# A change to a kernel

A Trainium2 kernel in raw Bass. Each change is traced through the code before it is run; then its result is given, and at the end why.

## The inputs

From the reference program:

~~~python
kernel_name = 'mk_hybrid_d2_jaxref_r4_c755e7'
~~~

The reference program's inputs, by name, type and shape:

~~~text
L0_attn_a_x: float32 [4, 1024, 256]
L0_attn_a_ln_g: float32 [256]
L0_attn_a_ln_b: float32 [256]
L0_attn_a_W_in: float32 [256, 1024]
L0_attn_a_conv_w: float32 [512, 1, 4]
L0_attn_a_conv_b: float32 [512]
L0_attn_a_W_xproj: float32 [512, 48]
L0_attn_a_W_dt: float32 [16, 512]
L0_attn_a_b_dt: float32 [512]
L0_attn_a_A_log: float32 [512, 16]
L0_attn_a_D: float32 [512]
L0_attn_a_W_out: float32 [512, 256]
L0_attn_b_w: float32 [256]
L0_attn_b_u: float32 [256]
L0_attn_b_rk: float32 [256]
L0_attn_b_rv: float32 [256]
L0_attn_b_rr: float32 [256]
L0_attn_b_crk: float32 [256]
L0_attn_b_crr: float32 [256]
L0_attn_b_Wk: float32 [256, 256]
L0_attn_b_Wv: float32 [256, 256]
L0_attn_b_Wr: float32 [256, 256]
L0_attn_b_Wck: float32 [1024, 256]
L0_attn_b_Wcv: float32 [256, 1024]
L0_attn_b_Wcr: float32 [256, 256]
L0_attn_b_ln1_g: float32 [256]
L0_attn_b_ln1_b: float32 [256]
L0_attn_b_ln2_g: float32 [256]
L0_attn_b_ln2_b: float32 [256]
L0_ffn_W_router: float32 [8, 256]
L0_ffn_b_router: float32 [8]
L0_ffn_experts_inter: float32 [8, 256, 1024]
L0_ffn_experts_out: float32 [8, 1024, 256]
L1_attn_a_A_log: float32 [256, 16]
L1_attn_a_D_param: float32 [256]
L1_attn_a_W_delta: float32 [256, 256]
L1_attn_a_b_delta: float32 [256]
L1_attn_a_W_B: float32 [256, 16]
L1_attn_a_W_C: float32 [256, 16]
L1_attn_a_W_router: float32 [256, 4]
L1_attn_a_Wg: float32 [4, 256, 512]
L1_attn_a_Wu: float32 [4, 256, 512]
L1_attn_a_Wd: float32 [4, 512, 256]
L1_attn_a_wn_exp: float32 [4, 512]
L1_attn_a_norm_w: float32 [256]
L1_attn_b_wq: float32 [256, 64]
L1_attn_b_bq: float32 [64]
L1_attn_b_wqc: float32 [64, 128]
L1_attn_b_bqc: float32 [128]
L1_attn_b_wqr: float32 [256, 128]
L1_attn_b_bqr: float32 [128]
L1_attn_b_wkv: float32 [256, 64]
L1_attn_b_bkv: float32 [64]
L1_attn_b_wkr: float32 [256, 128]
L1_attn_b_bkr: float32 [128]
L1_attn_b_wkc: float32 [64, 128]
L1_attn_b_bkc: float32 [128]
L1_attn_b_wv: float32 [64, 256]
L1_attn_b_bv: float32 [256]
L1_attn_b_wo: float32 [256, 256]
L1_attn_b_bo: float32 [256]
L1_ffn_Wr: float32 [256, 16]
L1_ffn_Wg: float32 [16, 256, 128]
L1_ffn_Wu: float32 [16, 256, 128]
L1_ffn_Wd: float32 [16, 128, 256]
L1_ffn_Sg: float32 [256, 256]
L1_ffn_Su: float32 [256, 256]
L1_ffn_Sd: float32 [256, 256]
~~~

## The kernel

This version passes the check below. Parts that the changes do not touch are left out, as marked.

~~~python
# ... lines 1 to 3 stand in the diff
from concourse import mybir
F32, BF16, I32 = mybir.dt.float32, mybir.dt.bfloat16, mybir.dt.int32
ACT, ALU, AX = mybir.ActivationFunctionType, mybir.AluOpType, mybir.AxisListType
P = 128
NB, L, D = 4, 1024, 256
T_ALL = NB * L
NT = T_ALL // P
DT = D // P
CH = 512
NC = T_ALL // CH
TPC = CH // P
CPB = L // CH
LN_EPS = 1e-5
BAR_B_MAX, H_MAX = 10.0, 10000.0
class Engine:
# ... lines 19 to 21 left out
    def did(self, inst):
        self.n += 1
        inst.then_inc(self.sem, 1)
        return (self.sem, self.n)
    def wait(self, *marks):
        for m in marks:
            if m is None:
                continue
            if type(m) is list:
                self.wait(*m)
                continue
            sem, value = m
            if self.seen.get(sem.name, 0) < value:
                self.e.wait_ge(sem, value)
                self.seen[sem.name] = value
    def own(self):
        return (self.sem, self.n)
# ... lines 39 to 41 left out
        self.V = Engine(nc.vector, "vector", stack, nc)
        self.S = Engine(nc.scalar, "scalar", stack, nc)
        self.G = Engine(nc.gpsimd, "gpsimd", stack, nc)
        self.T = Engine(nc.tensor, "tensor", stack, nc)
# ... lines 46 to 61 left out
class Memory:
    def __init__(self, K):
        self.K, self.stack = K, ExitStack()
        K.stage += 1
        self.tag = f"s{K.stage}_"
    def sb(self, name, shape, dt=F32):
        return self.stack.enter_context(self.K.nc.sbuf_tensor(self.tag + name, shape, dt))
    def ps(self, name, shape, dt=F32):
        return self.stack.enter_context(self.K.nc.psum_tensor(self.tag + name, shape, dt))
    def free(self):
        self.K.barrier()
        self.stack.close()
def mid(ap, n):
    p, c = ap.shape
    return ap.unsqueeze(1).to_broadcast([p, n, c])
# ... lines 77 to 83 stand in the diff
    for i in range(n):
        V.did(V.e.bn_stats(st[:, i, :], src[:, i, :]))
    V.wait(V.own())
    for i in range(n):
# ... lines 88 to 186 stand in the diff
    V.wait(V.did(V.e.tensor_copy(dst[0:96, :], src[0:96, :])))
    V.did(V.e.tensor_tensor(rest[32:64, :], src[32:64, :], dst[32:64, :], ALU.subtract))
    V.wait(V.did(V.e.tensor_tensor(rest[64:96, :], src[64:96, :], dst[64:96, :], ALU.subtract)))
    V.did(V.e.tensor_copy(dst[32:64, :], rest[32:64, :]))
    V.wait(V.did(V.e.tensor_copy(dst[64:96, :], rest[64:96, :])))
    V.wait(V.did(V.e.tensor_tensor(rest[64:96, :], rest[64:96, :], dst[64:96, :], ALU.subtract)))
    return V.did(V.e.tensor_copy(dst[64:96, :], rest[64:96, :]))
def mamba_stage(K, W):
    V, S, G, T, Q = K.V, K.S, K.G, K.T, K.Q
    X = K.X
    DI, NS, R = 512, 16, 16
    ND = DI // P
    M = Memory(K)
    ln_buffers(M, TPC)
    w_in = M.sb("w_in", [P, DT, 2 * DI])
    w_bc = M.sb("w_bc", [P, ND, 3, 2 * NS])
# ... lines 203 to 207 left out
    A = M.sb("A", [P, ND, NS])
    sel = M.sb("selectors", [96, 32, P], BF16)
    loads = [
# ... lines 211 to 216 left out
        K.dma(Q, A[:], W["L0_attn_a_A_log"].rearrange("(k p) n -> p k n", p=P), "weights"),
        K.dma(Q, sel[:], W["const_selectors"], "weights"),
# ... lines 219 to 223 left out
    S.wait(S.did(S.e.activation(A[:], A[:], ACT.Exp)))
    V.wait(S.own())
    a_ready = V.did(V.e.tensor_scalar(A[:], A[:], -1.0, None, ALU.mult))
    for e in (V, S, G, T):
        e.wait(loaded, a_ready)
    sc = Scan(K, M, ND, NS)
    xn = M.sb("xn", [P, TPC, D])
# ... lines 231 to 236 left out
    dtu = [M.sb(f"dtu{i}", [P, ND, CH]) for i in range(2)]
    BC3 = [M.sb(f"BC3_{i}", [96, CH], BF16) for i in range(2)]
    rest = M.sb("bc_rest", [96, CH])
    dtr = M.sb("dt_rank", [R, CH])
    fp = M.ps("front", [P, CH])
    st = {"bank": None, "chunk_done": [None, None], "hT_free": None, "ready": [None, None],
          "hist": None}
# ... lines 244 to 258 stand in the diff
            for i in range(TPC):
                T.did(T.e.transpose(fp[:, i * P:(i + 1) * P], xn[:, i, k * P:(k + 1) * P], K.ident[:]))
            made = T.own()
            yield
            S.wait(made, st["hT_free"])
            st["bank"] = S.did(S.e.activation(hT[:, k, :], fp[:], ACT.Identity,
                                              bias=lnv[:, k, 1:2], scale=lnv[:, k, 0:1]))
            yield
        hT_ready = st["bank"]
        V.wait(st["hist"])
        if c % CPB:
            hist = V.did(V.e.tensor_copy(uraw[:, :, 0:3], uraw[:, :, CH:CH + 3]))
        else:
            hist = V.did(V.e.memset(uraw[:, :, 0:3], 0.0))
        for e in range(2 * ND):
            T.wait(hT_ready, st["bank"])
            for k in range(DT):
                T.did(T.e.matmul(fp[:], w_in[:, k, e * P:(e + 1) * P], hT[:, k, :],
                                 start=k == 0, stop=k == DT - 1))
            made = T.own()
            yield
            S.wait(made, hist, st["chunk_done"][r])
            to = uraw[:, e, 3:3 + CH] if e < ND else zs[r][:, e - ND, :]
            st["bank"] = S.did(S.e.activation(to, fp[:], ACT.Copy))
            if e == ND - 1:
                u_ready = st["bank"]
# ... lines 285 to 287 left out
            d = e - ND
            V.wait(u_ready, st["u_free"] if "u_free" in st else None)
            V.wait(V.did(V.e.tensor_scalar(cv[:, d, :], uraw[:, d, 0:CH], vec[:, d, 0:1], vec[:, d, 4:5],
                                           ALU.mult, ALU.add)))
            for t in range(1, 4):
                V.wait(V.did(V.e.scalar_tensor_tensor(cv[:, d, :], uraw[:, d, t:t + CH], vec[:, d, t:t + 1],
                                                      cv[:, d, :], ALU.mult, ALU.add)))
# ... lines 295 to 301 stand in the diff
        yield
        yield
        T.wait(S.own(), st["bank"])
        for k in range(ND):
            T.did(T.e.matmul(fp[0:96, :], w_bc[:, k, :, :].rearrange("p a b -> p (a b)"), u[r][:, k, :],
                             start=k == 0, stop=k == ND - 1))
        made = T.own()
        yield
        split_done = split3(K, fp, BC3[r], rest, [made, st["chunk_done"][r]])
        yield
        T.wait(split_done)
        for k in range(ND):
            T.did(T.e.matmul(fp[0:R, :], w_dtr[:, k, :], u[r][:, k, :], start=k == 0, stop=k == ND - 1))
        made = T.own()
        yield
        S.wait(made)
        st["bank"] = S.did(S.e.activation(dtr[:], fp[0:R, :], ACT.Copy))
        yield
        ab = cv
        for d in range(ND):
            T.wait(st["bank"])
            T.did(T.e.matmul(fp[:], w_dt[:, d * P:(d + 1) * P], dtr[:], start=True, stop=True))
            made = T.own()
            yield
            S.wait(made, st["u_free"])
            S.did(S.e.activation(ab[:, d, :], fp[:], ACT.Abs, bias=vec[:, d, 5:6]))
            V.wait(S.own())
            relu = V.did(V.e.tensor_scalar(dt[r][:, d, :], fp[:], vec[:, d, 5:6], 0.0, ALU.add, ALU.max))
            st["bank"] = [S.own(), relu]
            yield
        S.wait(S.own())
        S.wait(S.did(S.e.activation(ab[:], ab[:], ACT.Exp, scale=-1.0)))
        S.did(S.e.activation(ab[:], ab[:], ACT.Ln, bias=1.0))
        yield
        yield
        V.wait(S.own(), V.own())
        made = V.did(V.e.tensor_tensor(dt[r][:], dt[r][:], ab[:], ALU.add))
        st["u_free"] = made
# ... lines 340 to 368 stand in the diff
SLOTS = SLOT_TILES * P
ZERO_ROW = SLOTS
DROPPED = 1 << 20
def prepare_tiles(K, M, c, xn, xT, bank, wait, have_ln=True):
    V, S, T = K.V, K.S, K.T
    ready = wait
    if have_ln:
        tiles = slice(TPC * c, TPC * (c + 1))
        ready = layernorm_tiles(K, M, K.X[:, tiles, :], xn, TPC, wait)
    marks = []
    for k in range(DT):
        T.wait(ready, bank.free)
        for i in range(TPC):
            T.did(T.e.transpose(bank.ap[:, i * P:(i + 1) * P], xn[:, i, k * P:(k + 1) * P], K.ident[:]))
        S.wait(T.own(), wait)
        bank.free = S.did(S.e.activation(xT[:, k, :], bank.ap[:], ACT.Copy))
        marks.append(bank.free)
    return ready, marks
# ... lines 387 to 389 left out
class Routing:
    def __init__(self, K, M, E, capacity=None):
        self.K, self.M, self.E, self.cap = K, M, E, capacity
# ... lines 393 to 413 left out
    def run(self, made, bias=None, normalise=False):
        K, E = self.K, self.E
        V, S, T = K.V, K.S, K.T
# ... lines 417 to 422 left out
        V.wait(made)
        if bias is not None:
            v(V.e.tensor_tensor(p[:], self.logits[:], mid(bias, NT), ALU.add))
        else:
            v(V.e.tensor_copy(p[:], self.logits[:]))
        v(V.e.tensor_reduce(red[:], p[:], AX.X, ALU.max))
# ... lines 429 to 431 left out
        v(V.e.tensor_reduce(red[:], p[:], AX.X, ALU.add))
# ... lines 433 to 436 left out
        for i in range(2):
            v(V.e.tensor_reduce(self.w[i][:], a[:], AX.X, ALU.max))
            v(V.e.tensor_tensor(b[:], a[:], last(self.w[i][:], E), ALU.is_equal))
            v(V.e.tensor_tensor(b[:], b[:], mid(self.rev[:], NT), ALU.mult))
            v(V.e.tensor_reduce(red[:], b[:], AX.X, ALU.max))
# ... lines 442 to 450 left out
        T.did(T.e.matmul(self.within[:].rearrange("p t e -> p (t e)"), K.before[:],
# ... lines 452 to 461 left out
        if self.cap is None:
            v(V.e.tensor_scalar(self.keep[:], mid(K.iota[:, 0:NT], E), float(P), None, ALU.mult))
            v(V.e.tensor_tensor(count[:], last(self.cum[:, :, NT - 1], NT), self.keep[:], ALU.is_gt))
            v(V.e.tensor_reduce(self.nt[:], count[:], AX.X, ALU.add))
# ... lines 466 to 506 left out
    def scatter(self, rows, routed):
        K, G = self.K, self.K.G
        G.wait(routed, K.sorted_read)
        for t in range(NT):
            for i in range(2):
                done = K.count(G.e.indirect_dma_start(
# ... lines 513 to 515 left out
    def combine(self, stored, into, ring=4):
        K, V, G = self.K, self.K.V, self.K.G
# ... lines 518 to 520 left out
        for t in range(NT):
# ... lines 522 to 528 left out
            V.wait(arrived, K.x_ready)
# ... lines 530 to 534 left out
def moe0_stage(K, W):
    V, S, G, T, Q = K.V, K.S, K.G, K.T, K.Q
    E, I = 8, 1024
# ... lines 538 to 540 left out
    M = Memory(K)
    ln_buffers(M, TPC)
    R = Routing(K, M, E, CAP)
    wr = M.sb("w_router", [P, DT, E])
    rb = M.sb("b_router", [P, E])
    xn = M.sb("xn", [P, NT, D])
# ... lines 547 to 563 left out
    for c in range(NC):
        r = c % 2
        _, marks = prepare_tiles(K, M, c, xn[:, TPC * c:TPC * (c + 1), :], xT[r], tbank[r], [used[r], K.x_ready])
# ... lines 567 to 604 left out
    for e in range(E):
# ... lines 606 to 622 left out
        h_ready = [S.own(), V.own()]
# ... lines 624 to 627 left out
        T.wait(h_ready)
# ... lines 629 to 646 left out
    K.sorted_read = [rows_here[0], rows_here[1]]
    R.combine(out_stored, K.X)
    K.x_ready = V.own()
    M.free()
def do(E, issue, *marks):
    E.wait(*marks)
    return E.did(issue())
# ... lines 654 to 666 left out
        self.ln, self.done = ln, None
        self.xn, self.hh, self.xa, self.mx, self.pp, self.aa, self.m0 = xn, hh, xa, mx, pp, aa, m0
        self.k, self.v, self.sr, self.kw, self.ea, self.eb, self.rr = k, v, sr, kw, ea, eb, rr
        self.d1, self.scr = d1, scr
def rwkv_stage(K, W):
    V, S, G, T, Q = K.V, K.S, K.G, K.T, K.Q
    X = K.X
# ... lines 674 to 676 left out
    M = Memory(K)
# ... lines 678 to 696 left out
    def lane(i):
# ... lines 698 to 701 left out
        ln = tuple(M.sb(f"l{i}_{n}", sh) for n, sh in (("st", [P, TPC, 6]), ("mv", [P, TPC, 2]),
# ... lines 703 to 709 left out
    def bank(kind):
        turn[kind] += 1
        return {"t": tb, "p": pb, "k": kb, "o": ob}[kind][turn[kind] % 2]
    def to_channels(src, dst, gain, bias, ready, free):
        marks = []
        for k in range(DT):
            f = bank("t")
            T.wait(ready, f.free)
# ... lines 718 to 733 left out
    carry = {n: [M.sb(f"carry_{n}{i}", [P, DT, 1]) for i in range(2)] for n in ("xa", "mx", "rr", "pp", "aa", "xb")}
# ... lines 735 to 740 left out
    def chunk(c):
        b = lanes[c % 2]
        x4 = X[:, TPC * c:TPC * (c + 1), :]
        first = c % CPB == 0
        for e in (V, S, G, T):
            e.wait(b.done)
        xn_ready = layernorm_tiles(K, b, x4, b.xn, TPC, K.x_ready)
        yield
        h_ready = layernorm_tiles(K, b, b.xn, b.hh, TPC, xn_ready)
# ... lines 750 to 756 left out
        for kind, dst in (("k", b.k), ("v", b.v), ("r", b.sr)):
# ... lines 758 to 795 left out
        pp = do(V, lambda: V.e.tensor_tensor(b.pp[:, :, 1:], b.eb[:], b.mx[:, :, 1:], ALU.add), ln_r, col)
# ... lines 797 to 819 left out
        gated = do(V, lambda: V.e.tensor_tensor(b.rr[:], b.rr[:], b.sr[:], ALU.mult), y, sr)
        yield
        for i in range(0, TPC, 2):
            f = bank("t")
            T.wait(gated, f.free)
# ... lines 825 to 828 left out
            x1 = f.free = do(V, lambda: V.e.tensor_tensor(
# ... lines 830 to 832 left out
        h_ready = layernorm_tiles(K, b, b.xn, b.hh, TPC, x1)
# ... lines 834 to 851 left out
        for i in range(TPC):
# ... lines 853 to 857 left out
            c_made = T.own()
# ... lines 859 to 867 left out
        b.done = [V.own(), S.own(), G.own(), T.own()]
    run_lanes(chunk, NC, 14)
    K.x_ready = V.own()
    M.free()
def expert_tiles(K, M, R, E, F, w_gu, w_d, routed, scattered, rms=False):
    V, S, G, T, Q = K.V, K.S, K.G, K.T, K.Q
# ... lines 874 to 876 left out
    RING = 4
# ... lines 878 to 885 left out
    rs = [M.sb(f"inverse_rms{i}", [P, 1]) for i in range(4)]
# ... lines 887 to 901 left out
    def load(j):
        Q.wait(rows_free[j % RING])
        rows_here[j] = K.dma(Q, rows[j % RING][:], K.sorted_in[j * P:(j + 1) * P, :], f"rows{j % RING}")
    def transpose(j):
        b = tb[j % len(tb)]
        T.wait(rows_here[j], b.free)
        for k in range(DT):
            T.did(T.e.transpose(b.ap[:, k * P:(k + 1) * P], rows[j % RING][:, k * P:(k + 1) * P], K.ident[:]))
        rows_free[j % RING] = T.own()
        b.free = xT_ready[j] = do(S, lambda: S.e.activation(
            xT[j % 2][:], b.ap[:, 0:DT * P].rearrange("p (k q) -> p k q", k=DT), ACT.Copy), T.own(), xT_free[j % 2])
    def up(j):
# ... lines 914 to 916 left out
        for at in range(0, 2 * F, CH):
            n = min(CH, 2 * F)
            for k in range(DT):
                T.did(T.e.matmul(b.ap[:, at:at + n], xT[j % 2][:, k, :],
                                 gu_flat[:, bass.ds(expert[j] * (DT * 2 * F) + (k * 2 * F + at), n)],
                                 start=k == 0, stop=k == DT - 1))
        xT_free[j % 2] = T.own()
        gate = do(S, lambda: S.e.activation(act[j % 2][:], b.ap[:, 0:F], ACT.Silu), T.own(), mid_ready.get(j - 2))
        b.free = mid_ready[j] = do(V, lambda: V.e.tensor_tensor(
            mid_[j % 2][:], act[j % 2][:], b.ap[:, F:2 * F], ALU.mult), gate, mid_free[j % 2], rs_ready.get(j - 2))
        if rms:
            s4 = ss[j % 4]
            sqd = do(S, lambda: S.e.activation(sq[:], mid_[j % 2][:], ACT.Square, accum_out=s4[:]),
                     mid_ready[j], rs_ready.get(j - 4), S.own())
            ve = do(V, lambda: V.e.tensor_scalar(s4[:], s4[:], 1.0 / F, 1e-6, ALU.mult, ALU.add), sqd)
            rs_ready[j] = do(G, lambda: G.e.tensor_tensor(rs[j % 4][:], s4[:], K.neghalf[:, 0:1], ALU.pow),
                             ve, stored_mark.get(j - 4))
    stored_mark = {}
    def turn(j):
        b = hb[j % len(hb)]
        T.wait(mid_ready[j], b.free)
        for k in range(FK):
            T.did(T.e.transpose(b.ap[:, k * P:(k + 1) * P], mid_[j % 2][:, k * P:(k + 1) * P], K.ident[:]))
# ... lines 940 to 942 left out
    def down(j):
        b = ob[j % len(ob)]
        T.wait(midT_ready[j], b.free)
        for k in range(FK):
            T.did(T.e.matmul(b.ap[:, 0:D], midT[j % 2][:, k, :],
                             d_flat[:, bass.ds(expert[j] * (FK * D) + k * D, D)], start=k == 0, stop=k == FK - 1))
        midT_free[j % 2] = T.own()
        o = out[j % RING]
        if rms:
            b.free = do(S, lambda: S.e.activation(o[:], b.ap[:, 0:D], ACT.Copy, scale=rs[j % 4][:]),
                        T.own(), stored[j % RING], rs_ready[j])
        else:
            b.free = do(S, lambda: S.e.activation(o[:], b.ap[:, 0:D], ACT.Copy), T.own(), stored[j % RING])
        stored_mark[j] = b.free
        Q.wait(b.free)
        stored[j % RING] = K.dma(Q, K.sorted_out[j * P:(j + 1) * P, :], o[:], f"store{j % RING}")
    for j in range(RING - 1):
        load(j)
    for i in range(n_tiles + 3):
# ... lines 962 to 969 left out
        if i + RING - 1 < n_tiles:
            load(i + RING - 1)
    K.sorted_read = [rows_here[j] for j in range(n_tiles - RING, n_tiles)]
    return stored
def ssm1_stage(K, W):
    V, S, G, T, Q = K.V, K.S, K.G, K.T, K.Q
    X, E, F, NS = K.X, 4, 512, 16
    M = Memory(K)
    R = Routing(K, M, E)
    y_rows = M.sb("y_rows", [P, NT, D])
    norm_w = M.sb("norm_w", [P, D])
    M0, M = M, Memory(K)
    ln_buffers(M, TPC)
    w_delta = M.sb("w_delta", [P, DT, D])
    w_bc = M.sb("w_bc", [P, DT, 3, 2 * NS])
    w_router = M.sb("w_router", [P, DT, E])
    vec = M.sb("ssm_vectors", [P, DT, 2])
    A = M.sb("A", [P, DT, NS])
    sel = M.sb("selectors", [96, 32, P], BF16)
    K.dma(Q, w_delta[:], W["L1_attn_a_W_delta"].rearrange("(k p) e -> p k e", p=P), "weights")
    K.dma(Q, w_router[:], W["L1_attn_a_W_router"].rearrange("(k p) e -> p k e", p=P), "weights")
    for j in range(3):
        K.dma(Q, w_bc[:, :, j, 0:NS], W["L1_attn_a_W_B"].rearrange("(k p) e -> p k e", p=P), "weights")
        K.dma(Q, w_bc[:, :, j, NS:], W["L1_attn_a_W_C"].rearrange("(k p) e -> p k e", p=P), "weights")
    K.dma(Q, vec[:], W["ssm_vectors"], "weights")
    K.dma(Q, A[:], W["L1_attn_a_A_log"].rearrange("(k p) n -> p k n", p=P), "weights")
    K.dma(Q, norm_w[:], W["L1_norm_w"], "weights")
    loaded = K.dma(Q, sel[:], W["const_selectors"], "weights")
    S.wait(loaded)
    V.wait(S.did(S.e.activation(A[:], A[:], ACT.Exp)))
    a_ready = V.did(V.e.tensor_scalar(A[:], A[:], -1.0, None, ALU.mult))
    for e in (V, S, G, T):
        e.wait(loaded, a_ready)
    sc = Scan(K, M, DT, NS)
    xn = M.sb("xn", [P, TPC, D])
    xT = [M.sb(f"xT{i}", [P, DT, CH]) for i in range(2)]
    dt = [M.sb(f"dt{i}", [P, DT, CH]) for i in range(2)]
    dtu = [M.sb(f"dtu{i}", [P, DT, CH]) for i in range(2)]
    BC3 = [M.sb(f"BC3_{i}", [96, CH], BF16) for i in range(2)]
    y = [M.sb(f"y{i}", [P, DT, CH]) for i in range(2)]
    rest, ab = M.sb("bc_rest", [96, CH]), M.sb("softplus", [P, DT, CH])
    stat = M.sb("stat", [P, 4])
    small = M.sb("bound", [1, 8])
# ... lines 1013 to 1027 stand in the diff
            for i in range(TPC):
                T.did(T.e.transpose(fp[:, i * P:(i + 1) * P], xn[:, i, k * P:(k + 1) * P], K.ident[:]))
            st["xn_free"] = made = T.own()
            yield
            st["bank"] = do(S, lambda: S.e.activation(xT[r][:, k, :], fp[:], ACT.Copy), made, st["done"][r])
            yield
        x_here = st["bank"]
        T.wait(x_here)
        for k in range(DT):
            T.did(T.e.matmul(fp[0:96, :], w_bc[:, k, :, :].rearrange("p a b -> p (a b)"), xT[r][:, k, :],
                             start=k == 0, stop=k == DT - 1))
        made = T.own()
        yield
        max_b = do(V, lambda: V.e.tensor_reduce(stat[0:NS, 2:3], fp[0:NS, :], AX.X, ALU.max,
                                                apply_absolute_value=True), made, V.own(), st.get("stat_read"))
        st["bank"] = split_done = split3(K, fp, BC3[r], rest, [made, st["done"][r], V.own()])
        yield
        for d in range(DT):
            T.wait(st["bank"])
            for k in range(DT):
                T.did(T.e.matmul(fp[:], w_delta[:, k, d * P:(d + 1) * P], xT[r][:, k, :],
                                 start=k == 0, stop=k == DT - 1))
            made = T.own()
            yield
            a1 = do(S, lambda: S.e.activation(ab[:, d, :], fp[:], ACT.Abs, bias=vec[:, d, 0:1]), made, st.get("ab_free"))
            st["bank"] = do(V, lambda: V.e.tensor_scalar(dt[r][:, d, :], fp[:], vec[:, d, 0:1], 0.0, ALU.add, ALU.max), a1)
# ... lines 1054 to 1059 left out
        made_dtu = do(G, lambda: G.e.tensor_tensor(dtu[r][:], dt[r][:], xT[r][:], ALU.mult), made_dt)
# ... lines 1061 to 1063 left out
        s2 = do(V, lambda: V.e.tensor_reduce(ab[:, :, 0], dtu[r][:], AX.X, ALU.add, apply_absolute_value=True), made_dtu)
        s3 = do(V, lambda: V.e.tensor_reduce(stat[:, 1:2], ab[:, :, 0], AX.X, ALU.max), s2)
        T.wait(s1, s3, st["bank"])
        for j in range(3):
            T.did(T.e.matmul(fp[0:1, j * P:(j + 1) * P], stat[:, j:j + 1], K.ident[:], start=True, stop=True))
        st["ab_free"] = s3
        made = st["stat_read"] = T.own()
# ... lines 1071 to 1073 left out
        V.wait(made)
        v(V.e.tensor_reduce(small[:, 0:3], fp[0:1, 0:3 * P].rearrange("p (a b) -> p a b", a=3), AX.X, ALU.max))
        st["bank"] = V.own()
        v(V.e.tensor_tensor(small[:, 3:5], small[:, 0:2], small[:, 2:3].to_broadcast([1, 2]), ALU.mult))
        if c % CPB:
# ... lines 1079 to 1085 left out
        st["ready"][r] = [made_dtu, made_dt, split_done]
# ... lines 1087 to 1089 left out
    def clipped(sc, r, n, c):
# ... lines 1091 to 1094 left out
        with V.e.If(regs[c] > 0):
            V.e.drain()
            for d in range(DT):
                V.e.tensor_tensor(sc.dBu[r][:, d, :], dt[q][:, d, :], sc.Bb[r][:], ALU.mult)
            V.e.drain()
            V.e.tensor_scalar(sc.dBu[r][:], sc.dBu[r][:], BAR_B_MAX, -BAR_B_MAX, ALU.min, ALU.max)
            V.e.drain()
            V.e.tensor_tensor(sc.dBu[r][:], sc.dBu[r][:], xT[q][:], ALU.mult)
            if c % CPB:
                V.e.tensor_copy(state[:], sc.carry[:, n, :])
            else:
                V.e.memset(state[:], 0.0)
            with V.e.Fori(0, CH) as t:
                V.e.drain()
                V.e.tensor_tensor(state[:], state[:], sc.dA[r][:, :, bass.ds(t, 1)], ALU.mult)
                V.e.drain()
                V.e.tensor_tensor(state[:], state[:], sc.dBu[r][:, :, bass.ds(t, 1)], ALU.add)
# ... lines 1112 to 1142 stand in the diff
    w_gu = M.sb("w_gate_up", [P, E, DT, 2 * F])
    w_d = M.sb("w_down", [P, E, F // P, D])
    gain = M.sb("inner_gain", [P, E, F // P])
    K.dma(Q, gain[:], W["L1_inner_gain"], "weights")
    for e in range(E):
        for j, n in enumerate(("Wg", "Wu")):
            K.dma(Q, w_gu[:, e, :, j * F:(j + 1) * F], W["L1_attn_a_" + n][e].rearrange("(k p) f -> p k f", p=P), "weights")
        loaded = K.dma(Q, w_d[:, e, :, :], W["L1_attn_a_Wd"][e].rearrange("(k p) c -> p k c", p=P), "weights")
    routed = R.run(T.own(), normalise=True)
    scattered = R.scatter(y_rows, routed)
# ... lines 1153 to 1158 left out
    R.combine(stored, y_rows)
# ... lines 1160 to 1162 left out
    for t in range(NT):
        do(S, lambda: S.e.activation(sq[:], y_rows[:, t, :], ACT.Square, accum_out=sums[:, t:t + 1]), S.own())
    ve = do(V, lambda: V.e.tensor_scalar(sums[:], sums[:], 1.0 / D, 1e-6, ALU.mult, ALU.add), S.own())
    rt_ready = do(G, lambda: G.e.tensor_tensor(rt[:], sums[:], K.neghalf[:], ALU.pow), ve)
    scaled = do(V, lambda: V.e.tensor_tensor(y_rows[:], y_rows[:], mid(norm_w[:], NT), ALU.mult), S.own())
    for t in range(NT):
        do(V, lambda: V.e.scalar_tensor_tensor(X[:, t, :], y_rows[:, t, :], rt[:, t:t + 1], X[:, t, :],
                                               ALU.mult, ALU.add), rt_ready, scaled)
    K.x_ready = V.own()
    M.free()
def moe1_stage(K, W):
    V, S, G, T, Q = K.V, K.S, K.G, K.T, K.Q
    X, E, F, FS = K.X, 16, 128, 256
    M = Memory(K)
    R = Routing(K, M, E)
    ln_buffers(M, TPC)
    xn = M.sb("xn", [P, NT, D])
# ... lines 1180 to 1201 left out
    for c in range(NC):
        r = c % 2
        _, marks = prepare_tiles(K, M, c, xn[:, TPC * c:TPC * (c + 1), :], xT[r], tbank, [used[r], K.x_ready])
# ... lines 1205 to 1210 left out
        for f in range(FS // P):
            made = []
            for j in range(2):
# ... lines 1214 to 1219 left out
                made.append((b, T.own()))
            (gb, g_made), (ub, u_made) = made
# ... lines 1222 to 1225 left out
        for i in range(0, TPC, 2):
# ... lines 1227 to 1233 left out
            xt = X[:, TPC * c + i:TPC * c + i + 2, :]
# ... lines 1235 to 1241 left out
    K.x_ready = V.own()
    R.combine(stored, X)
    K.x_ready = V.own()
    M.free()
def attention_stage(K, W):
    V, S, G, T, Q = K.V, K.S, K.G, K.T, K.Q
    X = K.X
# ... lines 1249 to 1252 left out
    M = Memory(K)
# ... lines 1254 to 1274 left out
    xn = M.sb("xn", [P, TPC, D])
# ... lines 1276 to 1308 left out
    ready = {}
    st = {"xT_free": None, "staged": {"q": None, "k": None}, "mx": None, "m_stored": None, "part_free": None}
    def unit_a(u):
        b, ct, r = u // DT, u % DT, u % 2
        if ct == 0:
            for c2 in range(CPB):
                c = b * CPB + c2
                normed = layernorm_tiles(K, M, X[:, TPC * c:TPC * (c + 1), :], xn, TPC, [st["xT_free"], K.x_ready])
                for k in range(DT):
                    T.wait(normed, mb.free)
# ... lines 1319 to 1333 left out
        for j, n in enumerate("qk"):
            for c2 in range(CPB):
# ... lines 1336 to 1341 left out
                else:
# ... lines 1343 to 1351 left out
                    summed = do(V, lambda: V.e.tensor_tensor(pre[:], pre[:], pre2[:], ALU.add), V.own())
                    made = do(S, lambda: S.e.activation(full[:], pre[:], ACT.Gelu), summed, st.get("full_free"))
# ... lines 1354 to 1362 left out
            Q.wait(p3, st.get("stacked_" + n))
# ... lines 1364 to 1411 left out
        Q.wait(m3, st.get("m_stacked"))
# ... lines 1413 to 1417 left out
        ready[u] = [v_ready, st["m_stacked"], st["stacked_q"], st["stacked_k"]]
# ... lines 1419 to 1421 left out
    def unit_b(u):
        b, ct, r = u // DT, u % DT, u % 2
        T.wait(ready[u])
        for hg in range(2):
            for qh in range(2):
                last_kt = 4 * qh + 3
                for kt in range(last_kt + 1):
# ... lines 1429 to 1444 left out
                    weighed = S.own()
                    yield
                    T.wait(weighed, ob.free if kt == 0 else None)
# ... lines 1448 to 1452 left out
                ob.free = taken = do(S, lambda: S.e.activation(oT[:], ob.ap[:], ACT.Copy), T.own(), st.get("oT_free"))
                T.wait(taken, mb.free)
                for t in range(4):
                    T.did(T.e.transpose(mb.ap[:, t * P:(t + 1) * P], oT[:, t * P:(t + 1) * P], K.ident[:]))
                st["oT_free"] = T.own()
                v4 = mb.ap[:].rearrange("p (t h d) -> p t h d", t=4, h=4)
                rc = do(V, lambda: V.e.reciprocal(rec[:], v4[:, :, :, HD]), T.own(), st.get("rec_free"))
# ... lines 1460 to 1468 left out
        if ct == DT - 1:
            for t in range(KT):
                T.wait(mb.free, V.own())
                for k in range(DT):
                    T.did(T.e.transpose(mb.ap[:, k * P:(k + 1) * P], O[:, t, k * P:(k + 1) * P], K.ident[:]))
                o_read[0] = T.own()
                taken = do(S, lambda: S.e.activation(oTT[:], mb.ap[:, 0:D].rearrange("p (k q) -> p k q", k=DT), ACT.Copy),
                           T.own(), st.get("oTT_free"))
# ... lines 1477 to 1480 left out
                xt = X[:, b * KT + t, :]
                s1 = do(V, lambda: V.e.tensor_tensor(xt, xt, mb.ap[:, D:2 * D], ALU.add), T.own(), K.x_ready)
# ... lines 1483 to 1486 left out
    for _ in unit_a(0):
        pass
    for u in range(n_units):
        side = unit_a(u + 1) if u + 1 < n_units else iter(())
        for _ in unit_b(u):
            for _ in range(5):
                next(side, None)
        for _ in side:
            pass
    K.x_ready = V.own()
# ... lines 1497 to 1501 left out
def build_program(nc, W, x_in, out, stages):
    with ExitStack() as stack:
        K = Core(nc, stack)
        K.X = stack.enter_context(nc.sbuf_tensor("residual", [P, NT, D], F32))
        K.ident = stack.enter_context(nc.sbuf_tensor("identity", [P, P], F32))
        K.neghalf = stack.enter_context(nc.sbuf_tensor("neghalf", [P, NT], F32))
        K.V.did(K.V.e.memset(K.neghalf[:], -0.5))
        half = K.V.own()
        K.dma(K.Q, K.ident[:], W["const_identity"], "x")
        K.x_ready = K.dma(K.Q, K.X[:], x_in.rearrange("(t p) c -> p t c", p=P), "x")
        for e in (K.V, K.S, K.G, K.T):
            e.wait(K.x_ready, half)
        K.iota, K.before, K.ones_bf = (stack.enter_context(nc.sbuf_tensor(n, [P, P], t)) for n, t in
                                       (("iota", F32), ("before", BF16), ("ones_bf", BF16)))
        K.dma(K.Q, K.iota[:], W["const_iota"], "const")
        K.dma(K.Q, K.before[:], W["const_before"], "const")
        consts = K.dma(K.Q, K.ones_bf[:], W["const_ones"], "const")
        K.sorted_in = nc.dram_tensor("sorted_rows", [SLOTS, D], F32, kind="Internal").ap()
        K.sorted_out = nc.dram_tensor("sorted_results", [SLOTS + 1, D], F32, kind="Internal").ap()
        zeros = stack.enter_context(nc.sbuf_tensor("zeros", [P, D], F32))
        K.G.wait(K.G.did(K.G.e.memset(zeros[:], 0.0)))
        for s0 in range(0, SLOT_TILES, 8):
# ... lines 1524 to 1530 stand in the diff
            STAGES[s](K, W)
        K.Q.wait(K.x_ready)
        stored = K.dma(K.Q, out.rearrange("(t p) c -> p t c", p=P), K.X[:], "out")
        K.Q.wait(stored)
        K.barrier()
def prepare(inputs):
    bf16 = mybir.dt.np(BF16)
# ... lines 1538 to 1549 left out
    sel = np.zeros((96, 32, P), np.float32)
    for j in range(32):
        sel[[j, 32 + j, 64 + j], j, :] = 1
    W["const_selectors"] = sel.astype(bf16)
# ... lines 1554 to 1591 left out
def kernel(**inputs):
    import concourse.bacc as _bacc
    from concourse.bass_utils import run_bass_kernel_spmd as _run
    nc = _bacc.Bacc("TRN2", target_bir_lowering=False, num_devices=1)
    x, W = prepare(inputs)
# ... lines 1597 to 1603 left out
~~~

## The check

Each version is built for the chip and then run in the instruction-level simulator with its race detector on. The run must end, and the outputs must be finite and agree with the reference within bounds. A version can fail by a data race, a semaphore race, a deadlock, NaN or inf, wrong values, a read of memory that it has not written, or a refusal by the build. The simulator fills memory that was never written with NaN and refuses most reads of bytes that still belong to an earlier tile. The race detector takes semaphore waits and drains, with what follows from them, as order. Queue order serves between TensorE's matmuls and transposes, except in the row-tile case below; on another engine it does not order a compute instruction's write after an earlier compute instruction's read, whatever the distance. It also counts as data races, when nothing orders them, two engines on one PSUM bank and 32-partition quadrant, reads included; two matmuls from different row tiles of one tiling mode into one bank and quadrant; and two Pool instructions in which different Q7 cores both read or both write the same 16 partitions, the cores being counted from each operand's start partition. A wait on an engine's compute instruction covers its earlier compute instructions. Most reads of SBUF or PSUM bytes last written under another tensor's name are refused, padding included.

## Change 1, to the kernel above

~~~diff
--- before.py
+++ after.py
@@ -1,3 +1,4 @@
+import itertools
 from contextlib import ExitStack
 import numpy as np
 import concourse.bass as bass
@@ -77,7 +78,7 @@
 def last(ap, n):
     p, a = ap.shape
     return ap.unsqueeze(2).to_broadcast([p, a, n])
-def layernorm_tiles(K, M, src, dst, n, wait, eps=LN_EPS, tag=""):
+def layernorm_stats(K, M, src, n, wait, eps=LN_EPS):
     V, G = K.V, K.G
     st, mv, ve, rs = M.ln
     V.wait(wait)
@@ -88,99 +89,120 @@
         V.did(V.e.bn_aggr(mv[:, i, :], st[:, i, :]))
     V.wait(V.own())
     G.wait(V.did(V.e.tensor_scalar(ve[:, 0:n], mv[:, 0:n, 1], eps, None, ALU.add)))
-    V.wait(G.did(G.e.tensor_tensor(rs[:, 0:n], ve[:, 0:n], K.neghalf[:, 0:n], ALU.pow)))
+    return G.did(G.e.tensor_tensor(rs[:, 0:n], ve[:, 0:n], K.neghalf[:, 0:n], ALU.pow))
+def layernorm_apply(K, M, src, dst, n, stats):
+    V = K.V
+    st, mv, ve, rs = M.ln
+    V.wait(stats)
     for i in range(n):
         V.did(V.e.tensor_scalar(dst[:, i, :], src[:, i, :], mv[:, i, 0:1], rs[:, i:i + 1],
                                 ALU.subtract, ALU.mult))
     return V.own()
+def layernorm_tiles(K, M, src, dst, n, wait):
+    return layernorm_apply(K, M, src, dst, n, layernorm_stats(K, M, src, n, wait))
 def ln_buffers(M, n):
     M.ln = (M.sb("ln_stats", [P, n, 6]), M.sb("ln_meanvar", [P, n, 2]),
             M.sb("ln_vareps", [P, n]), M.sb("ln_rstd", [P, n]))
 class Scan:
+    AHEAD, RING = 2, 3
     def __init__(self, K, M, nd, ns):
         self.K, self.M, self.nd, self.ns = K, M, nd, ns
-        self.dA = [M.sb(f"dA{i}", [P, nd, CH]) for i in range(2)]
-        self.dBu = [M.sb(f"dBu{i}", [P, nd, CH]) for i in range(2)]
-        self.h = [M.sb(f"h{i}", [P, nd, CH]) for i in range(2)]
-        self.Bb = [M.sb(f"Bb{i}", [P, CH]) for i in range(2)]
+        self.dA = [M.sb(f"dA{i}", [P, nd, CH]) for i in range(self.RING)]
+        self.dBu = [M.sb(f"dBu{i}", [P, nd, CH]) for i in range(self.RING)]
+        self.Bb = [M.sb(f"Bb{i}", [P, CH]) for i in range(self.RING)]
         self.carry = M.sb("carry", [P, ns, nd])
         self.Bps = M.ps("B_rows", [P, CH])
         self.Cps = [M.ps(f"C_rows{i}", [P, CH]) for i in range(2)]
         self.y = [M.ps(f"y_sum{i}", [P, CH]) for i in range(nd)]
-        self.i = 0
         self.b_copied = self.y_free = None
-        self.dbu_done = [None, None]
-        self.scanned = [None, None]
-        self.weighed = [None, None]
-        self.c_made, self.decayed = [None, None], [None, None]
-        self.summed = [None, None]
-    def prepare(self, n, dt, dtu, BC3, A, sel, ready):
-        K, nd = self.K, self.nd
+        self.dbu_done, self.decayed, self.scanned, self.c_made, self.weighed, self.summed = {}, {}, {}, {}, {}, {}
+    def prepare(self, g, dt, dtu, BC3, A, sel, ready):
+        K, nd, n, r = self.K, self.nd, g % self.ns, g % self.RING
         S, G, T = K.S, K.G, K.T
-        r = self.i % 2
-        self.i += 1
         T.wait(ready, self.b_copied)
         b_made = T.did(T.e.matmul(self.Bps[:], sel[:, n, :], BC3, start=True, stop=True))
-        T.wait(self.weighed[r])
-        self.c_made[r] = T.did(T.e.matmul(self.Cps[r][:], sel[:, 16 + n, :], BC3, start=True, stop=True))
-        S.wait(b_made, self.dbu_done[r])
+        before = g - self.RING
+        S.wait(b_made, self.dbu_done.get(before), self.scanned.get(before))
         self.b_copied = S.did(S.e.activation(self.Bb[r][:], self.Bps[:], ACT.Copy))
-        S.wait(ready, self.scanned[r])
+        S.wait(ready)
         for d in range(nd):
             S.did(S.e.activation(self.dA[r][:, d, :], dt[:, d, :], ACT.Exp, scale=A[:, d, n:n + 1]))
-        self.decayed[r] = S.own()
-        G.wait(ready, self.b_copied, self.scanned[r])
-        self.dbu_done[r] = G.did(G.e.tensor_tensor(self.dBu[r][:], dtu, mid(self.Bb[r][:], nd), ALU.mult))
-    def scan(self, c, n, r, general=None):
+        self.decayed[g] = S.own()
+        G.wait(ready, self.b_copied, self.summed.get(before))
+        self.dbu_done[g] = G.did(G.e.tensor_tensor(self.dBu[r][:], dtu, mid(self.Bb[r][:], nd), ALU.mult))
+    def rows_c(self, g, BC3, sel, ready):
+        T, n = self.K.T, g % self.ns
+        T.wait(ready, self.weighed.get(g - 2))
+        self.c_made[g] = T.did(T.e.matmul(self.Cps[g % 2][:], sel[:, 16 + n, :], BC3, start=True, stop=True))
+    def scan(self, g, general=None):
         nd, V = self.nd, self.K.V
-        first_chunk = c % CPB == 0
-        V.wait(self.decayed[r], self.dbu_done[r], self.summed[r])
+        c, n, r = g // self.ns, g % self.ns, g % self.RING
+        V.wait(self.decayed[g], self.dbu_done[g])
         for d in range(nd):
             V.did(V.e.tensor_tensor_scan(
-                self.h[r][:, d, :], self.dA[r][:, d, :], self.dBu[r][:, d, :],
-                0.0 if first_chunk else self.carry[:, n, d:d + 1], ALU.mult, ALU.add))
+                self.dBu[r][:, d, :], self.dA[r][:, d, :], self.dBu[r][:, d, :],
+                0.0 if c % CPB == 0 else self.carry[:, n, d:d + 1], ALU.mult, ALU.add))
         if general is not None:
             general(self, r, n, c)
-        self.scanned[r] = V.own()
-        V.wait(self.scanned[r])
-        V.did(V.e.tensor_copy(self.carry[:, n, :], self.h[r][:, :, CH - 1]))
-        V.wait(self.c_made[r], V.own())
-        self.weighed[r] = V.did(V.e.tensor_tensor(
-            self.h[r][:], self.h[r][:], mid(self.Cps[r][:], nd), ALU.mult))
-    def total(self, n, r):
-        T = self.K.T
-        T.wait(self.weighed[r])
+        self.scanned[g] = V.own()
+    def weigh(self, g):
+        nd, V, n, r = self.nd, self.K.V, g % self.ns, g % self.RING
+        V.wait(self.scanned[g])
+        V.did(V.e.tensor_copy(self.carry[:, n, :], self.dBu[r][:, :, CH - 1]))
+        V.wait(self.c_made[g], V.own())
+        self.weighed[g] = V.did(V.e.tensor_tensor(
+            self.dBu[r][:], self.dBu[r][:], mid(self.Cps[g % 2][:], nd), ALU.mult))
+    def total(self, g):
+        T, n, r = self.K.T, g % self.ns, g % self.RING
+        T.wait(self.weighed[g])
         if n == 0:
             T.wait(self.y_free)
         for d in range(self.nd):
-            T.did(T.e.matmul(self.y[d][:], self.K.ident[:], self.h[r][:, d, :],
+            T.did(T.e.matmul(self.y[d][:], self.K.ident[:], self.dBu[r][:, d, :],
                              start=n == 0, stop=n == self.ns - 1))
-        self.summed[r] = T.own()
-def run_scan(sc, front, back, operands, general=None):
-    for _ in front(0):
-        pass
-    sc.prepare(0, *operands(0))
+        self.summed[g] = T.own()
+def run_scan(sc, front, take_y, back, operands, general=None):
+    n_side = sum(1 for _ in front(0))
+    last_side = sc.ns - 1 - sc.AHEAD
+    n_total = NC * sc.ns
+    def prepare(g):
+        sc.prepare(g, *operands(g // sc.ns))
+    def rows_c(g):
+        dt, dtu, BC3, A, sel, ready = operands(g // sc.ns)
+        sc.rows_c(g, BC3, sel, ready)
+    for g in range(sc.AHEAD):
+        prepare(g)
+    rows_c(0)
     for c in range(NC):
-        side = front(c + 1) if c + 1 < NC else iter(())
-        left = sc.pairs
+        side = itertools.chain(back(c - 1) if c else (), front(c + 1) if c + 1 < NC else ())
+        pairs = -(-(n_side + 8) // 2)
         for n in range(sc.ns):
-            r = (c * sc.ns + n) % 2
-            slots = sc.ns - 1 - n
-            if n + 1 < sc.ns:
-                sc.prepare(n + 1, *operands(c))
-            take = -(-left // slots) if slots else 0
-            left -= take
-            next(side, None) if take else None
-            if slots == 0:
+            g = c * sc.ns + n
+            left = last_side + 1 - n
+            take = -(-pairs // left) if left > 0 else 0
+            pairs -= take
+            if left == 0:
                 for _ in side:
                     pass
-                if c + 1 < NC:
-                    sc.prepare(0, *operands(c + 1))
-            sc.scan(c, n, r, general)
-            sc.total(n, r)
-            for _ in range(2 * take - 1):
+            if g + sc.AHEAD < n_total:
+                prepare(g + sc.AHEAD)
+            if take:
                 next(side, None)
-        back(c)
+            sc.scan(g, general)
+            if take > 1:
+                next(side, None)
+                next(side, None)
+            sc.weigh(g)
+            if g + 1 < n_total:
+                rows_c(g + 1)
+            if n == 0 and c:
+                take_y(c - 1)
+            sc.total(g)
+            for _ in range(1 + 2 * max(0, take - 2) if take else 0):
+                next(side, None)
+    take_y(NC - 1)
+    for _ in back(NC - 1):
+        pass
 def split3(K, src, dst, rest, ready):
     V = K.V
     V.wait(ready)
@@ -244,15 +266,17 @@
     def front(c):
         r = c % 2
         x4 = X[:, TPC * c:TPC * (c + 1), :]
-        normed = layernorm_tiles(K, M, x4, xn, TPC, [st["hT_free"], K.x_ready])
-        yield
-        yield
-        V.wait(normed)
-        added = V.did(V.e.tensor_tensor(x4, x4, xn[:], ALU.add))
-        K.x_written[c] = added
-        V.wait(added)
-        h_ready = layernorm_tiles(K, M, xn, xn, TPC, None)
-        yield
+        yield
+        stats = layernorm_stats(K, M, x4, TPC, K.x_ready)
+        yield
+        yield
+        V.wait(st["hT_free"])
+        normed = layernorm_apply(K, M, x4, xn, TPC, stats)
+        stats = layernorm_stats(K, M, xn, TPC, normed)
+        K.x_written[c] = added = V.did(V.e.tensor_tensor(x4, x4, xn[:], ALU.add))
+        yield
+        yield
+        h_ready = layernorm_apply(K, M, xn, xn, TPC, [stats, added])
         yield
         for k in range(DT):
             T.wait(h_ready, st["bank"])
@@ -295,7 +319,7 @@
             yield
         st["hT_free"] = T.own()
         st["hist"] = V.own()
-        S.wait(V.own(), S.own())
+        S.wait(st["hist"], S.own())
         S.did(S.e.activation(u[r][:], cv[:], ACT.Silu))
         S.did(S.e.activation(zs[r][:], zs[r][:], ACT.Silu))
         st["u_free"] = S.own()
@@ -340,29 +364,36 @@
         G.wait(made)
         st["ready"][r] = [G.did(G.e.tensor_tensor(dtu[r][:], dt[r][:], u[r][:], ALU.mult)), made, split_done]
         yield
-    def back(c):
+    def take_y(c):
         r = c % 2
-        V.wait(sc.summed[0], sc.summed[1])
+        V.wait(sc.summed[(c + 1) * NS - 1])
         for d in range(ND):
             V.did(V.e.scalar_tensor_tensor(u[r][:, d, :], u[r][:, d, :], vec[:, d, 6:7], sc.y[d][:],
                                            ALU.mult, ALU.add))
         sc.y_free = V.own()
-        V.wait(V.own())
+    def back(c):
+        r = c % 2
+        yield
+        yield
+        yield
+        V.wait(sc.y_free)
         gated = V.did(V.e.tensor_tensor(u[r][:], u[r][:], zs[r][:], ALU.mult))
-        T.wait(gated)
+        yield
         for i in range(0, TPC, 2):
-            T.wait(st["bank"])
+            T.wait(st["bank"], gated)
             for j in range(2):
                 for k in range(ND):
                     T.did(T.e.matmul(fp[:, j * D:(j + 1) * D], u[r][:, k, (i + j) * P:(i + j + 1) * P],
                                      w_out[:, k, :], start=k == 0, stop=k == ND - 1))
+            made = T.own()
+            yield
             xt = X[:, TPC * c + i:TPC * c + i + 2, :]
-            V.wait(T.own(), K.x_written[c])
+            V.wait(made, K.x_written[c])
             st["bank"] = V.did(V.e.tensor_tensor(xt, xt, fp[:].rearrange("p (a b) -> p a b", a=2), ALU.add))
+            yield
         st["chunk_done"][r] = [T.own(), V.own()]
     K.x_written = [None] * NC
-    sc.pairs = 21
-    run_scan(sc, front, back, lambda c: (dt[c % 2], dtu[c % 2][:], BC3[c % 2][:], A, sel, st["ready"][c % 2]))
+    run_scan(sc, front, take_y, back, lambda c: (dt[c % 2], dtu[c % 2][:], BC3[c % 2][:], A, sel, st["ready"][c % 2]))
     K.x_ready = V.own()
     M.free()
 SLOT_TILES = 80
@@ -1013,15 +1044,21 @@
     flag = [M.sb(f"clip_flag{i}", [1, 1], I32) for i in range(2)]
     state = M.sb("clipped_state", [P, DT])
     fp = M.ps("front", [P, CH])
-    st = {"bank": None, "ready": [None, None], "done": [None, None], "xn_free": None}
+    st = {"bank": None, "ready": [None, None], "done": [None, None], "xn_free": None,
+          "y_read": [None, None]}
     V.did(V.e.memset(stat[:], 0.0))
     V.did(V.e.memset(small[:], 0.0))
     V.wait(V.own())
     def front(c):
         r = c % 2
         V.wait(st["done"][r])
-        normed = layernorm_tiles(K, M, X[:, TPC * c:TPC * (c + 1), :], xn, TPC, [st["xn_free"], K.x_ready])
-        yield
+        x4 = X[:, TPC * c:TPC * (c + 1), :]
+        yield
+        stats = layernorm_stats(K, M, x4, TPC, K.x_ready)
+        yield
+        yield
+        V.wait(st["xn_free"])
+        normed = layernorm_apply(K, M, x4, xn, TPC, stats)
         yield
         for k in range(DT):
             T.wait(normed, st["bank"])
@@ -1112,31 +1149,37 @@
                 V.e.drain()
                 V.e.tensor_scalar(state[:], state[:], H_MAX, -H_MAX, ALU.min, ALU.max)
                 V.e.drain()
-                V.e.tensor_copy(sc.h[r][:, :, bass.ds(t, 1)], state[:])
+                V.e.tensor_copy(sc.dBu[r][:, :, bass.ds(t, 1)], state[:])
             V.e.drain()
-    def back(c):
+    def take_y(c):
         r = c % 2
-        V.wait(sc.summed[0], sc.summed[1], st["done"][r])
+        V.wait(sc.summed[(c + 1) * NS - 1], st["y_read"][r])
         for d in range(DT):
             V.did(V.e.scalar_tensor_tensor(y[r][:, d, :], xT[r][:, d, :], vec[:, d, 1:2], sc.y[d][:],
                                            ALU.mult, ALU.add))
-        sc.y_free = y_made = V.own()
-        T.wait(y_made)
+        sc.y_free = st["done"][r] = V.own()
+    def back(c):
+        r = c % 2
+        y_made = st["done"][r]
+        for i in range(0, TPC, 2):
+            T.wait(st["bank"], y_made)
+            for j in range(2):
+                for k in range(DT):
+                    T.did(T.e.transpose(fp[:, j * D + k * P:j * D + (k + 1) * P],
+                                        y[r][:, k, (i + j) * P:(i + j + 1) * P], K.ident[:]))
+            made = T.own()
+            yield
+            st["bank"] = do(S, lambda: S.e.activation(
+                y_rows[:, TPC * c + i:TPC * c + i + 2, :], fp[:].rearrange("p (a c) -> p a c", a=2), ACT.Copy), made)
+            yield
         for i in range(TPC):
             for k in range(DT):
                 T.did(T.e.matmul(R.logits[:, TPC * c + i, :], y[r][:, k, i * P:(i + 1) * P], w_router[:, k, :],
                                  start=k == 0, stop=k == DT - 1))
-        for i in range(0, TPC, 2):
-            T.wait(st["bank"])
-            for j in range(2):
-                for k in range(DT):
-                    T.did(T.e.transpose(fp[:, j * D + k * P:j * D + (k + 1) * P],
-                                        y[r][:, k, (i + j) * P:(i + j + 1) * P], K.ident[:]))
-            st["bank"] = do(S, lambda: S.e.activation(
-                y_rows[:, TPC * c + i:TPC * c + i + 2, :], fp[:].rearrange("p (a c) -> p a c", a=2), ACT.Copy), T.own())
-        st["done"][r] = [T.own(), V.own()]
-    sc.pairs = 11
-    run_scan(sc, front, back, lambda c: (dt[c % 2], dtu[c % 2][:], BC3[c % 2][:], A, sel, st["ready"][c % 2]),
+        st["y_read"][r] = T.own()
+        yield
+        yield
+    run_scan(sc, front, take_y, back, lambda c: (dt[c % 2], dtu[c % 2][:], BC3[c % 2][:], A, sel, st["ready"][c % 2]),
              clipped)
     M.free()
     M = M0
@@ -1524,7 +1567,6 @@
             for to in (K.sorted_in, K.sorted_out):
                 K.dma(K.G, to[s0 * P:(s0 + 8) * P, :].rearrange("(p a) c -> p a c", p=P), mid(zeros[:], 8), "zeros")
         K.sorted_read = K.dma(K.G, K.sorted_out[SLOTS:SLOTS + 1, :], zeros[0:1, :], "zeros")
-        K.G.wait(K.sorted_read)
         for e in (K.V, K.S, K.G, K.T):
             e.wait(consts)
         for s in stages:
~~~

### Trace

1. Hunks in order.
- Import of itertools.
- layernorm split into `layernorm_stats` and `layernorm_apply`, sharing `M.ln`; the `tag` and `eps` parameters leave `layernorm_tiles`.
- Scan: dA, dBu, Bb become rings of 3; `h` is gone and the scan writes dBu in place; marks become dictionaries keyed by g; Cps keeps 2 banks.
- `run_scan`: prepare runs two ahead, `rows_c` one ahead, `back` is a generator chained before `front(c+1)`, `take_y` is new.
- mamba: front, `take_y`, `back`.
- ssm1: the same, with `y_read`, and `done` now set in `take_y`.
- build_program: `K.G.wait(K.sorted_read)` removed.

2. Space in mamba. Old: dA, dBu and h at 2 each of 8 KiB = 96 KiB, Bb 4 KiB. New: dA and dBu at 3 each = 96 KiB, Bb 6 KiB. Growth is 2 KiB per partition. ssm1: 48 KiB both times, plus 2 KiB. Growth is small; the total cannot be formed because lines are left out. PSUM is unchanged: Bps, two Cps, four y and fp make 8 banks.

3. Does the ring of 3 protect dBu? `prepare(g+2)` is issued in iteration g, before `scan(g)`, and writes slot (g+2)%3, the slot of g-1. G waits `summed.get(g-1)`. `total(g-1)` was issued in iteration g-1, so the mark exists. summed(g-1) is a T mark behind `T.wait(weighed[g-1])`, so the scan, the carry copy and the weigh are covered. dA[r]: S waits `scanned.get(before)`, and `scanned` follows `general`. Bb[r]: S waits `dbu_done[before]`, the G reader; the clipped branch reads sc.Bb in V before its final drain. Its instructions are not counted by `did`, so scanned = V.own() marks the scans, not the branch.

4. Does that leave the branch open? In `clipped`, V reads Bb[r] and dA[r] and writes dBu[r] uncounted. Formerly `scanned` had the same value, with only S and G waiting on it; dBu was guarded by `scanned` too. Lines 1091 to 1094 are left out. Whether the branch runs depends on `regs[c] > 0`; the flag is data-dependent and normally zero. Now dBu is better guarded, by `summed`. Bb gains `scanned`. Within `clipped`, the first drain orders the scan's writes before the dBu rewrite. The recurrence reads `sc.dBu[r][:, :, t]` and then writes state into the same column t, with drains between. Columns past t stay intact. This closes.

5. Is the in-place scan legal? `tensor_tensor_scan` has data0 dA, data1 dBu, out dBu, one element per step at the same address, reading before writing. Two SBUF inputs rule out the 2-port split. The same pattern stands in the passing code as `scalar_tensor_tensor(cv ... cv)`. This closes. Carry: scan(g) reads carry[:, n, :] written 16 iterations earlier by `tensor_copy` in weigh. `V.wait(self.c_made[g], V.own())` after the copy waits for it. Copy after scan: `V.wait(self.scanned[g])`. carry's write after the scan's read is ordered by that same wait. weigh overwrites dBu after the copy's read; V.own() includes the copy.

6. Cps: `rows_c(g+1)` writes bank (g+1)%2, last read by weigh(g-1); it waits `weighed.get(g+1-2)` = g-1, which exists. `c_made[g+1]` exists before weigh(g+1). rows_c(0) precedes the loop. BC3 for g+1 at c+1: `ready` of chunk c+1 must be set by then.

7. Does front(c+1) finish before prepare reads chunk c+1? ns=16, AHEAD=2, last_side=13. At n=13 left = 1; at n=14 left = 0, so `for _ in side: pass` drains the rest before `prepare(c*16+16)`, which belongs to chunk c+1. Good: prepare at n=14 is g+2 = 16(c+1). At n=14 the generators are complete, so st["ready"][(c+1)%2] is set. At n=15 left = -1, take 0.

8. Does back(c-1) run only after take_y(c-1)? take_y(c-1) is issued at n=0 of chunk c, after weigh(0) and rows_c, before total(0). Side steps issued before it at n=0: pairs = ceil((n_side+8)/2). mamba's n_side: front yields by hand 1+2+2+1=6, then DT*2=4, then e loop 8×1 plus the left-out and the printed ones, the old pairs being 21, so about 42. pairs about 25; at n=0 left=14, take=2. So before the scan one next, and after it two nexts: three steps before take_y. mamba `back` opens with three bare yields: next 1, 2 and 3 stop at the first, second and third yield. The code after the third, `V.wait(sc.y_free)`, runs on the fourth next, after take_y. The margin is exact, and a larger take changes only the nexts after total. Good.

9. ssm1: `back` has no leading yields. The first next runs `y_made = st["done"][r]` and the transposes at n=0, if take ≥1. n_side for ssm1's front: printed yields are 1, 2, 1 (the fourth sits in context after apply), then DT*2=4, then one after w_bc, one after split3, per d one plus those left out. Counted, they are 20 steps; pairs = ceil((20+8)/2) = 14. take at n=0 = ceil(14/14) = 1. So back(c-1)'s first next is issued before `sc.scan(16c)`, while take_y(c-1) comes after weigh. Suspicion: `st["done"][r]` at that moment is from chunk c-3, or None for c-1 = 0 and 1.

10. Does anything else delay it? `side = itertools.chain(back(c - 1) if c else (), front(c + 1) ...)` puts back first. For c=1, n=0: `if take: next(side, None)` enters back(0) with r=0; `y_made = st["done"][0]` is None by `"done": [None, None]`. `T.wait(st["bank"], y_made)` skips None. Then T transposes y[0][:, k, 0:128] and so on into fp, before take_y(0) has been issued. y[0] is a fresh tensor written only by take_y (`V.e.scalar_tensor_tensor(y[r][:, d, :]`). Lines 1013 to 1043 have some parts left out, but the printed `back` hunk starts with `r = c % 2` and `y_made = st["done"][r]`; its whole body is in the diff, with no yield between.

11. Does take reach 0 at n=0? Only if pairs were 0; pairs is at least 4. So take ≥ 1 for any n_side. T's queue then holds reads of y[0] ahead of `total(16)`, while V's writes in take_y wait on `summed[15]`, a T mark earlier than those transposes, and `y_read[0]`, None at this time.

12. What shows first? The transposes wait only for `st["bank"]`, set by front(1)'s last V read of fp during chunk 0; summed[15] is not waited. V's take_y waits T through summed[15], issued in iteration 15, before these transposes. Nothing orders the transpose's read of y[0] against V's later write, a race; the bytes read are also never written in this stage, and lie at addresses freed by mamba and the other stages through `Memory.free`. In execution, V must scan(16), weigh(16), and only then take_y(0), while T reads right after summed[15]: weigh(16) takes about 2048 elements or more, so the read comes first. It meets bytes unwritten or last written under another tensor's name, and the check refuses most such reads. The race detector could report too, but the refusal arises during the instruction itself.

13. Remaining places. mamba front: `layernorm_apply(xn, xn)` waits stats and added, so the in-place rewrite follows the add's read. `M.ln` reuse: layernorm_stats's second call writes mv after `V.wait(wait)` with normed. The removed `K.G.wait(K.sorted_read)`: the scatter waits K.sorted_read; zeros stays allocated. rwkv calls layernorm_tiles without eps or tag in all printed lines. ssm1 `done` = V.own() in take_y no longer covers T's reads of y, but `y_read` does, and xT's T readers precede.

14. Weighed: the early read of y[0] at c=1, n=0 is certain by issue order, since no wait can name a mark not yet made. An unordered read and write is the second reading of the same fault, ranked below because the bad read is met earlier. The forecast is a refused read of memory not written under that tensor's name, with a data race as the alternative.

Verdict before the run: it reads memory that it has not written, or goes out of bounds (chance of passing: 4 in 100).

### Result

The version failed with a data race.

~~~text
RaceCondition: Single-core race (core 0)
WRITE(s6_y0) without proper synchronization with prior op READ(s6_y0) which is PE instruction #3595, but this WRITE is only synchronized with PE instructions through #3593.
Prior Instruction I-14845 :  PE Matmult out=[dt.float32@s6_front_set:[[512, 128], [1, 128]]] in=[dt.float32@identity_set:[[128, 128], [1, 128]], dt.float32@s6_y0_set:[[1024, 128], [1, 128]]] start_tensor_calc=True stop_tensor_calc=True is_transpose=True tile_size=(128, 128) tile_position=(0, 0)  update:S[done_tensor]++1
Current Instruction I-14903 : DVE TensorScalarPtr wait:S[done_tensor]>=3593 out=[dt.float32@s6_y0_set:[[1024, 128], [1, 512]]] in=[dt.float32@s6_xT0_set:[[1024, 128], [1, 512]], dt.float32@s6_ssm_vectors_set+1:[[4, 128], [1, 1]], dt.float32@s6_y_sum0_set:[[512, 128], [1, 512]]] op0=AluOpType.mult reverse0=False op1=AluOpType.add reverse1=False apply_transpose=False is_tensor_scalar_addr=False is_scalar_tensor_tensor=True is_tensor_tensor_scan=False negate_second_output=False  update:S[done_vector]++1
~~~

## Trying a fix

Steps 9 to 11 found it: ssm1 `back(0)` reads y[0] before `take_y(0)` is issued. The PE transpose of `s6_y0` is #3595; the DVE write waits only for 3593. As in mamba, three bare yields can precede reading `st["done"][r]`, placing it after `take_y`.

~~~diff
--- before.py
+++ after.py
@@ -1161,4 +1161,7 @@
     def back(c):
         r = c % 2
+        yield
+        yield
+        yield
         y_made = st["done"][r]
         for i in range(0, TPC, 2):
~~~

At n=0 at most three steps precede `take_y(c-1)`: one before the scan and two after it. They stop at the three bare yields, so the fourth picks up the new mark and the transposes wait for it. `y_read` guards the next write. `back` now has nine yields against the eight counted, which the drain at n=14 absorbs. No space is added. A fault hidden later in ssm1 remains the main risk. Chance of passing: 88 in 100.

The patched version passed the check.

The run confirms that the three yields close the reported race; the patched version was not run on a chip. The patch cures the fault: the fourth step takes the mark that `take_y(c - 1)` has set. Holding the transposes behind `take_y(c - 1)` gives up no sound overlap, since those transposes need that result. Calling `take_y(c - 1)` before the first `next` would also do, but the vector engine would then wait on the last sum before its scan.

## Why change 1 failed

The rule is the check's: semaphore waits and drains, with what follows from them, order two engines. A wait on a mark that is still `None` adds no order, and from `back(2)` on the early read would have taken the mark of `take_y` two chunks earlier, which does not cover the new `y` either. Before the change `back(c)` ran in one piece after the chunk's last `total`: it wrote `y[r]`, took `y_made = V.own()`, and had `T.wait(y_made)` ahead of every read. `st["done"][r]` with `T.own()` guarded the next write.

A chip would be harmed too: the Trainium skill's architecture overview says engines run independently and unsynchronised access to the same memory is a real hazard. Here the transposes may also feed stale or unwritten `y` into `y_rows` (not run).

The trace in hindsight. Steps 9 to 12 reached the true cause, and step 12 even named the race. The miss is in the ranking of steps 12 and 14. Step 12 assumed "the refusal arises during the instruction itself" and so is met first. Nothing printed says the unwritten-read test reports before the race detector; the message shows only the race, and why the read was not refused is not shown. What the code did settle on every schedule was the missing wait between the transpose and `take_y`, whereas the check refuses most such reads but not all, so the race deserved first rank.

Step 2 also miscounts. In mamba each buffer is 8 KiB and there are six before and six after, 48 KiB, not 96; in the second state-space stage it is 24, not 48. The growth of 2 KiB stands. Step 12 makes the same slip: in that stage `weigh(16)` covers 2 × 512 = 1024 elements per partition, not 2048. Step 4 says that only S and G waited on the old `scanned`, but the old `scan` also had `V.wait(self.scanned[r])`. Step 10 says that parts of lines 1013 to 1043 are left out, but all of them are printed. None of these bears on the cause. The possibly unwritten read is the same fault, and the patched version does not have it.

To carry over. When a generator's steps are interleaved with a separately called producer, count which `next` comes before that call and check that the mark it reads from a dictionary is the one that this call sets, and not `None` or one left from an earlier round. Where one early read is both unordered and possibly unwritten, name the missing order, which holds on every schedule, beside the refusal, since the check refuses most such reads but not all.
